# Graph network with message passing, gated update and iterated refinement

A Trainium2 kernel in raw Bass, and a series of changes to it. Each change is traced through the code, then its result is given.

The kernel processes 16 graphs of 512 nodes and 128 channels in a software pipeline, where each step handles layer 1 of graph `b`, layer 0 of graph `c` and the adjacency of graph `d`. pe does the matmuls and transposes into eight PSUM banks, act and dve evacuate those banks and compute the pointwise parts, and pool takes SBUF-only arithmetic such as half of the edge products. Transposed adjacencies sit in two buffers, `adj_t[p]` and `adj_t[q]`, so the buffer that `b` reads is refilled for `d` in the same step. Many fp32 operands are split into high and low parts, and `product` sums three of their matmuls. Ordering across engines and between dependent operations of one engine, pe's in-order matmuls aside, comes from explicit semaphores, most of whose awaited counts are computed from the graph number.

## The inputs

The reference program's inputs, by name, type and shape:

~~~text
x: float32 [16, 512, 128]
adj: float32 [16, 512, 512]
L0_gnn_W: float32 [128, 128]
L0_gnn_b: float32 [128]
L0_ffn_weight: float32 [128, 128]
L0_ffn_bias: float32 [128]
L1_gnn_w_se: float32 [3, 128]
L1_gnn_b_se: float32 [3]
L1_gnn_conv1_w: float32 [128, 128, 1]
L1_gnn_bn1_g: float32 [128]
L1_gnn_bn1_b: float32 [128]
L1_gnn_bn1_m: float32 [128]
L1_gnn_bn1_v: float32 [128]
L1_gnn_conv2_w: float32 [128, 128, 17]
L1_gnn_bn2_g: float32 [128]
L1_gnn_bn2_b: float32 [128]
L1_gnn_bn2_m: float32 [128]
L1_gnn_bn2_v: float32 [128]
L1_gnn_w_msg: float32 [128, 128]
L1_gnn_b_msg: float32 [128]
L1_gnn_w_ih: float32 [384, 256]
L1_gnn_b_ih: float32 [384]
L1_gnn_w_hh: float32 [384, 128]
L1_gnn_b_hh: float32 [384]
L1_ffn_ln_w: float32 [128]
L1_ffn_ln_b: float32 [128]
L1_ffn_W: float32 [128, 128]
L1_ffn_b: float32 [128]
~~~

## The kernel

This version passes the check below. Parts that the changes do not touch are left out, as marked.

~~~python
from contextlib import ExitStack
import concourse.bass as bass
from concourse import mybir
F32 = mybir.dt.float32
BF16 = mybir.dt.bfloat16
F32R = mybir.dt.float32r
I32 = mybir.dt.int32
ALU = mybir.AluOpType
ACT = mybir.ActivationFunctionType
AX_X = mybir.AxisListType.X
P = 128
B, N, C = 16, 512, 128
NT = N // P
TAPS = 17
HALO = TAPS // 2
PHASE = N // 2 + HALO
EDGE = HALO // 2 - 1
INNER = N // 2 + 1
EPS = 1e-5
ITERS = 30
STEP = 0.01
GT = 8
GROUPS = B * NT // GT
GN = GT * P
NSE = 3
QUAD = 32
KD = 3 * QUAD + 3 * NSE
KB = 2 * QUAD + 1
LAG_S = 1
LAG_M = 4
LAG_P = 5
LAG_T = 6
PAIR = 2 * GT
LAG_ROOT = 3
BY_POWER = 4
LINKS = 7
EARLY = 7
SEED_SLOPE = -0.5
SEED = 1593424000.0 - 2.0 ** 31
# ... lines 40 to 42 left out
LESS = [3.0 * share * share for share in (SHARE_0, SHARE_1, SHARE_2)]
def wait(eng, sem, count):
    if not isinstance(count, int) or count > 0:
        eng.wait_ge(sem, count)
def settle(eng, passed):
    eng.sem_inc(passed, 1)
def tiles(ap):
    return ap.rearrange("p (t c) -> p t c", c=C)
def phases(ap):
    return ap.rearrange("p (m s) -> p s m", s=2)
def spread(col, n, width):
    return col.rearrange("p (t o) -> p t o", o=1).broadcast_to([P, n, width])
def build(nc, x, adj, w0, b0, wf, bf, w_se, b_se, conv1_w, bn1, conv2_w, bn2, w_msg, b_msg,
          w_ih, b_ih, w_hh, b_hh, ln_w, ln_b, w1, b1, out):
    with ExitStack() as ctx:
        def sb(name, shape, dt=F32):
            return ctx.enter_context(nc.sbuf_tensor(name, shape, dt))
        def sem(name):
            return ctx.enter_context(nc.semaphore(name))
# ... lines 62 to 74 left out
        def sba(name, shape, dt=F32):
            return phase_a.enter_context(nc.sbuf_tensor(name, shape, dt))
        def split(name, shape):
            return sba(name + "_h", shape, F32R), sba(name + "_l", shape, F32R)
        with ExitStack() as under:
            work = under.enter_context(nc.sbuf_tensor("work", [P, 20 * N], F32))
        sba("work_below", [P, 16 * N])
        edge_l = sba("edge_l", [P, NT, N], F32R)
        def piece(first, count):
            return work[:, first * N:(first + count) * N]
# ... lines 85 to 91 left out
        NSPLIT = TAPS + 10
# ... lines 93 to 127 left out
        with ExitStack() as under:
            emb_f = [[under.enter_context(nc.sbuf_tensor(f"emb_f{w}{k}", [KD, N], F32)) for k in range(2)] for w in range(2)]
            msg_tok = under.enter_context(nc.sbuf_tensor("msg_tok", [P, NT, C], F32))
# ... lines 131 to 135 left out
        with ExitStack() as under:
            n_act = under.enter_context(nc.sbuf_tensor("n_act", [P, N], F32))
# ... lines 138 to 146 left out
        psum = ctx.enter_context(nc.psum_tensor("psum", [P, 8, N], F32))
        bank = [psum[:, i, :] for i in range(8)]
        TURN_A, TURN_B, TURN_X, TOK, CONV, CHAN, DIST_A, DIST_B = range(8)
# ... lines 150 to 152 left out
        VAR = 2
        GUESS = [(1, 3), (0, 4)]
# ... lines 155 to 261 left out
        def graph(b):
            return bass.ds(b * NT, NT)
# ... lines 264 to 266 left out
        def col(v):
            return v.rearrange("(p o) -> p o", o=1)
# ... lines 269 to 272 left out
        EMB_BIAS = [(1, 0, 1.0), (1, 2, 1.0), (3, 2, 1.0), (5, 0, 2.0), (5, 1, 1.0), (7, 1, 1.0)]
        EMB_CONST = [(0, 0, 1.0), (0, 2, 1.0), (1, 1, -1.0), (2, 2, 1.0), (3, 0, 1.0), (3, 1, 1.0),
                     (4, 0, 2.0), (4, 1, 1.0), (5, 2, -1.0), (6, 1, 1.0), (7, 0, 1.0), (7, 2, 1.0)]
        NSMALL = len(small) + 4
# ... lines 277 to 282 left out
        NWEIGHTS = len(weights)
        FILLS = 8
        SUM_FILLS = 2
        sum_nat = [tiles(conv_pre[:]), tiles(n_act[:])]
        def embedding():
            at = 3 * C
            return bank[CONV + (FILLS - 2) % 4][:, at:at + NSE].rearrange("p (q t i) -> p q t i", q=1, t=1) \
                .broadcast_to([P, 4, 3, NSE])
        def parts_se(k):
            return wse[k][:, :, 0:3 * NSE].rearrange("p q (t i) -> p q t i", i=NSE)
# ... lines 293 to 319 left out
        def loaded(c, q):
            return (c + 2 - q) * 16
        def later(b):
            return b is not None and not (isinstance(b, int) and b == 0)
        def exists(b):
            return b is not None and not (isinstance(b, int) and b == B)
        def both(j):
            return j // 2 % 2
        def centred(j):
            return j % 2
        def pairs(i, j):
            return i * (GROUPS // 2) + j // 2 - BY_POWER // 2
        def ends(b, last):
            return isinstance(b, int) and b == last
# ... lines 334 to 374 left out
        def _(pool):
# ... lines 376 to 379 left out
                def pair(c):
                    return bcol[:, c:c + 2]
                count = [0]
                def link(ins):
                    count[0] += 1
                    ins.then_inc(s_chain, 1)
                    pool.wait_ge(s_chain, count[0])
# ... lines 387 to 395 left out
            def rstd(w, n):
                pool.wait_ge(s_stat[w], n + 1)
                settle(pool, s_passed_pool)
                pool.tensor_scalar(ln_ve[:, w, :], ln_stat[:, w, :, 2], 1.0 / C, EPS, ALU.mult, ALU.add).then_inc(s_rs[w], 1)
                pool.wait_ge(s_rs[w], 2 * n + 1)
                pool.tensor_tensor(ln_rs[:, w, :], ln_ve[:, w, :], half_neg[:, 0:NT], ALU.pow).then_inc(s_rs[w], 1)
            def edges(b, p, mt):
                pool.wait_ge(s_exp, 4 * b + mt + 1)
                pool.tensor_tensor(edge[:, mt, :], edge[:, mt, :], adj_t[p][:, mt, :], ALU.mult).then_inc(s_edge_p, 1)
            def edge_low(b, mt):
                pool.wait_ge(s_edge_hi_p, 2 * b + mt // 2 + 1)
                pool.tensor_tensor(edge_l[:, mt, :], edge[:, mt, :], edge_h[:, mt, :].bitcast(F32),
                                   ALU.subtract).then_inc(s_edge_lo_p, 1)
            def msg_low(b):
                pool.wait_ge(s_msg_hi, 2 * b + 2)
                pool.tensor_tensor(msg_l[:], msg_tok[:], msg_h[:].bitcast(F32),
                                   ALU.subtract).then_inc(s_msg_tok, 1)
            def power(j):
                pool.wait_ge(f_v, j + 1)
                half = slice(GT * (j % 2), GT * (j % 2) + GT)
                pool.tensor_tensor(f_rs[:, both(j), half], f_var[:, j, :], half_neg[:, 0:GT], ALU.pow).then_inc(f_pow, 1)
            def centre(j, s):
                pool.wait_ge(f_bn, s + 2)
                two = g_pair[j // 2][:].rearrange("p g n -> p (g n)").rearrange("p (q n) -> p q n", n=N)[:, 0:4:3, :] \
                    .rearrange("p g (t c) -> p g t c", c=C)
                means = f_stat[:].rearrange("p g o t w -> p (g o t) w")[:, :, 1].rearrange("p (q t) -> p q t", t=NT)[:, 4 * j:4 * j + 6:5, :] \
                    .rearrange("p g (t o) -> p g t o", o=1).broadcast_to([P, 2, NT, C])
                pool.tensor_tensor(two, two, means, ALU.subtract).then_inc(f_mean, 1)
            def scale(i, j, s):
                if isinstance(i, int) and i == 0 and j < BY_POWER:
                    pool.wait_ge(f_pow, j + 1)
                else:
                    pool.wait_ge(f_root, pairs(i, j) + 1)
                pool.wait_ge(f_mean, i * (GROUPS // 2) + j // 2 + 1)
# ... lines 430 to 440 left out
            def step(b, p, c, d):
# ... lines 442 to 449 left out
                        even = phases(h_full[:, 2 * k:2 * k + 2 * (EDGE + INNER)])[:, 0, inner]
                        ins = pool.tensor_tensor(diff[:, k, inner], even, odd, ALU.subtract)
                    ins.then_inc(s_diff, 1)
                    pool.wait_ge(s_diff_hi, b + 1)
                    pool.tensor_tensor(diff_s[1][:, :, inner], diff[:, :, inner], diff_s[0][:, :, inner].bitcast(F32),
                                       ALU.subtract).then_inc(s_diff_lo, 1)
                    for w in range(2):
                        pool.wait_ge(s_emb_sg, 2 * b + w + 1)
                        pool.tensor_tensor(emb_f[w][0][:], emb_f[w][0][:], emb_f[w][1][:], ALU.mult).then_inc(s_emb_v, 1)
                if b is None and c is not None:
                    pool.wait_ge(s_wload, 16 * NWEIGHTS)
                    pool.wait_ge(s_xs, 1)
                    for k in range(SUM_FILLS):
                        even, odd = (conv2_nat[:, :, 8 * k + h:8 * k + h + 7:2].rearrange("p i t -> p t i") for h in range(2))
                        pool.tensor_tensor(sum_nat[k], even, odd, ALU.add).then_inc(s_sums, 1)
                if l1:
                    msg_low(b)
                if c is not None:
                    rstd(1, c)
                if b is None:
                    rstd(0, d)
                if b is None and c is not None:
                    vectors()
                if l1:
                    if c is not None:
                        pool.wait_ge(s_norm[1], c + 1)
                    edges(b, p, 0)
                if later(b) and not ends(b, B - 1):
                    rstd(3, b - 1)
                if ends(b, B):
                    power(2)
                    power(3)
                    centre(2, 2)
                if l1:
                    edges(b, p, 2)
                    edge_low(b, 0)
                    edge_low(b, 2)
                if c is not None:
                    rstd(2, c)
                if l1:
                    pool.wait_ge(s_x_conv, 2 * b + 2)
                    wait(pool, s_z_ps, b)
                    pool.tensor_tensor(x_conv[1][:], conv_pre[:], x_conv[0][:].bitcast(F32), ALU.subtract).then_inc(s_x_conv_lo, 1)
                if ends(b, B - 1):
                    rstd(3, b - 1)
                    power(0)
                    centre(0, 0)
                    scale(0, 0, 0)
                    power(1)
                    scale(0, 1, 1)
                if d is not None:
                    if b is not None:
# ... lines 502 to 510 left out
        def _(pe):
            def keep_awake(bk, count):
                for _ in range(count):
                    pe.matmul(bank[bk][:, 0:P], ident[:], ident[:], start=True, stop=True)
# ... lines 515 to 528 left out
            def turn_weights(first, last):
                for f in range(first, last):
                    wait(pe, s_wlow, f - 3)
                    for i in range(4 if f < FILLS - 1 else 3):
                        k = 4 * f + i
                        rows = P
# ... lines 535 to 554 left out
            def w(j):
                return wt[0][:, j, :], wt[1][:, j, :]
            def product(dst, lhs, rhs, start=True, stop=True):
                pe.matmul(dst, lhs[0], rhs[0], start=start, stop=False)
                pe.matmul(dst, lhs[0], rhs[1], start=False, stop=False)
                return pe.matmul(dst, lhs[1], rhs[0], start=False, stop=stop)
            def cut(parts, first, count):
                return parts[0][:, first:first + count], parts[1][:, first:first + count]
            def turn(k, n):
                pe.wait_ge(s_norm[k], n + 1)
                for t in range(NT):
                    m = pe.transpose(bank[TURN_X][:, P * t:P * t + P], xh[:, t, :], ident[:])
                m.then_inc(s_turn[k], 1)
            def tokens(dst, lhs, weight, done):
                for t in range(NT):
                    m = pe.matmul(dst[:, C * t:C * t + C], lhs[:, P * t:P * t + P], w_full[:, weight, :], start=True, stop=True)
                m.then_inc(done, 1)
            def aggregate(q, first, last):
                for mt in range(first, last):
                    m = pe.matmul(bank[TURN_B], xs[:, mt, :], adj_t[q][:, mt, :], start=(mt == 0), stop=(mt == NT - 1))
                return m
            def adj_turn(d, p, mt):
                if mt >= 2:
                    pe.wait_ge(s_adjt_even if mt == 2 else s_adjt_odd, 2 * d + 1)
                bk = bank[TURN_A if mt % 2 == 0 else TURN_B]
                for t in range(NT):
                    m = pe.transpose(bk[:, P * t:P * t + P], adj_in[p][:, t, P * mt:P * mt + P], ident[:])
                m.then_inc(s_adj_turned, 1)
            def step(b, p, c, d):
                q = 1 - p
                l1 = exists(b)
                l0 = c is not None
                def turn_adjacency(first, last):
                    if first == 0:
                        pe.wait_ge(s_in[p], loaded(d, p))
                        if later(b):
                            pe.wait_ge(s_n_pre, b)
                    for mt in range(first, last):
                        adj_turn(d, p, mt)
# ... lines 594 to 626 left out
                if l1:
# ... lines 628 to 631 left out
                    wait(pe, s_x_nmp_lo, b)
                    product(bank[CHAN], w(CONV1), cut(xc_s, 0, N)).then_inc(s_conv1, 1)
                    pe.wait_ge(s_xc, b + 1)
                    pe.wait_ge(s_x2, b + 1)
                    tokens(bank[TOK], xc[p], MSG, s_msg)
                if l0:
# ... lines 638 to 640 left out
                    pe.wait_ge(s_adjt_even, 2 * c + 2)
                    pe.wait_ge(s_adjt_odd, 2 * c + 2)
                    if b is not None:
                        wait(pe, s_gh_n, b)
                    aggregate(q, 0, 2)
                if l1:
# ... lines 647 to 651 left out
                if l1:
                    common()
                if l0:
                    if b is None:
                        pe.wait_ge(s_wfull, 1)
# ... lines 657 to 677 left out
                if d is not None and b is not None:
                    turn_adjacency(0, 2)
                if l0:
                    if b is None:
                        keep_awake(TURN_B, 8)
                    if later(b):
                        pe.wait_ge(s_x3, b)
                    turn(1, c)
                conv2(15, 16)
                dist(2)
                dist(3)
                if l0:
                    if b is None:
                        keep_awake(TURN_B, 3)
                    pe.wait_ge(s_xt[1], c + 1)
                    pe.wait_ge(s_agg_scaled, c + 1)
                    tokens(bank[TOK], xh_t, WF, s_ffn)
                    if b is None:
                        turn_weights(4, FILLS)
                conv2(16, TAPS)
                if d is not None and b is None:
                    if l0:
                        pe.wait_ge(s_rows_read, 1)
                    turn_adjacency(0, 2)
                if l1:
                    x_in = cut(xc_s, 0, N)
                    pe.wait_ge(s_exp, 4 * b + 4)
                    product(bank[DIST_A], w(HH), x_in, stop=False)
                    product(bank[DIST_B], w(HH + 1), x_in, stop=False)
                if d is not None:
                    turn_adjacency(2, NT)
                if l1:
                    pe.wait_ge(s_msg_tok, b + 1)
                    for mt in (1, 0, 3, 2):
                        if mt % 2 == 0:
                            pe.wait_ge(s_edge_lo_p, 2 * b + mt // 2 + 1)
                        else:
                            pe.wait_ge(s_edge_lo_v, 2 * b + mt // 2 + 1)
                        m = product(bank[CHAN], (msg_h[:, mt, :], msg_l[:, mt, :]), (edge_h[:, mt, :], edge_l[:, mt, :]),
                                    start=(mt == 1), stop=(mt == 2))
                    m.then_inc(s_nmp, 1)
                    if d is not None:
                        pe.wait_ge(s_adjt_odd, 2 * d + 2)
                    elif not l0:
                        pe.wait_ge(s_gh_n, b)
                    product(bank[TURN_B], w(HH + 2), x_in).then_inc(s_ghn_ps, 1)
                    x_c, x_n = cut(x_conv, 0, N), cut(x_nmp, 0, N)
                    pe.wait_ge(s_x_conv, 2 * b + 1)
                    pe.wait_ge(s_x_conv_lo, b + 1)
                    product(bank[DIST_A], w(IH), x_c, start=False, stop=False)
                    product(bank[DIST_B], w(IH + 2), x_c, start=False, stop=False)
                if l0:
                    turn(2, c)
                    if b is None:
                        turn_sums()
                if l1:
                    pe.wait_ge(s_x_nmp, b + 1)
                    pe.wait_ge(s_x_nmp_lo, b + 1)
                    product(bank[DIST_A], w(IH + 1), x_n, start=False).then_inc(s_r_ps, 1)
                    if d is not None:
                        pe.wait_ge(s_adjt_even, 2 * d + 2)
                    else:
                        pe.wait_ge(s_n_pre, b)
                    product(bank[TURN_A], w(IH + 4), x_c, stop=False)
                    product(bank[TURN_A], w(IH + 5), x_n, start=False).then_inc(s_gin_ps, 1)
                if l1:
                    product(bank[DIST_B], w(IH + 3), x_n, start=False).then_inc(s_z_ps, 1)
            steps(pe, step)
            def product_group(it, k):
                s = (it - 1) * GROUPS + k
                pe.wait_ge(f_state, s + 1)
                for h in range(2):
                    for t in range(NT):
                        m = pe.matmul(y_ps[k % 2][:, h, C * t:C * t + C], y_all[:, GT * k + NT * h + t, :],
                                      w1c_t[:] if h == centred(k) else w1_t[:], start=(h == centred(k) and t == 0), stop=True, skip_group_check=True)
                    if h == 0 and ends(it, ITERS) and k == GROUPS - 1:
                        m.then_inc(f_half, 1)
                m.then_inc(f_mm, 1)
            def bias_free(it, k):
                if ends(it, 0) or (ends(it, 1) and k == 0):
                    pe.wait_ge(s_x3, B)
                elif ends(it, ITERS) and k > 0:
                    pe.wait_ge(f_out, k)
                else:
                    pe.wait_ge(f_u, it * GROUPS + k)
            def bias(k):
                four = bias1[:, 0:2, :].rearrange("p (o t) c -> p o (t c)", o=1).broadcast_to([KB, 2, 2 * C])
                pe.matmul(y_ps[k % 2][:, 1 - centred(k), :].rearrange("p (o n) -> p o n", o=2), ones_bf[:], four,
                          start=True, stop=False, skip_group_check=True)
            def ones_row(b):
                for t in range(0, NT, 2):
                    pe.matmul(bank[b][:, C * t:C * t + 2 * C], ones_bf[:],
                              bias1[:, 2:4, :].rearrange("p t c -> p (t c)"), start=(t == 0), stop=True,
                              skip_group_check=True)
            def slot(it, k):
# ... lines 773 to 776 left out
                if before is not None:
# ... lines 778 to 781 left out
                    elif ends(i, 0) and j == 1:
                        pe.wait_ge(s_r, B)
                        ones_row(DIST_A)
                    else:
                        pe.wait_ge(f_state, s - 1)
                    pe.wait_ge(f_norm, s + 1)
                for n in range(GT):
                    if before is not None:
                        if n == NT:
                            if ends(i, 0) and j == 0:
                                pe.wait_ge(s_x_nmp_lo, B)
                            else:
                                pe.wait_ge(f_state, s)
                        t = (n + NT * centred(j)) % GT
                        rows = P - 1 if n < NT else P
                        m = pe.transpose(g_ps[j % 2][0:rows, t // NT, P * (t % NT):P * (t % NT) + P],
                                         tiles(h_ring[j % 4])[:, t, 0:rows], ident[:])
# ... lines 799 to 805 left out
        def _(act):
            act.wait_ge(s_wturn0, 1)
            act.activation(w_full[:, W0:W0 + 2, :], tiles(bank[CONV])[:, 0:2, :], ACT.Copy).then_inc(s_wfull, 1)
            def vec(c):
                return bcol[:, c:c + 1]
            def weights_high(first, last):
                for f in range(first, last):
                    act.wait_ge(s_wturn, f + 1)
                    n = min(4, NSPLIT - 4 * f)
                    ins = act.activation(wt[0][:, 4 * f:4 * f + n, :], tiles(bank[CONV + f % 4])[:, 0:n, :], ACT.Copy)
                    if f == FILLS - 2:
                        ins = act.activation(parts_se(0), embedding(), ACT.Copy)
                    ins.then_inc(s_whigh, 1)
                if last < FILLS - 1:
                    return
                act.wait_ge(s_wturn, FILLS)
                act.activation(w1c_t[:], bank[CONV + (FILLS - 1) % 4][:, 2 * C:3 * C], ACT.Copy)
                act.activation(w1_t[:], bank[CONV + (FILLS - 1) % 4][:, 0:C], ACT.Copy)
                act.activation(w_full[:, MSG, :], bank[CONV + (FILLS - 1) % 4][:, C:2 * C], ACT.Copy).then_inc(s_whigh, 1)
                act.wait_ge(s_vectors, 1)
            def sums_high():
                for k in range(SUM_FILLS):
                    act.wait_ge(s_wturn, FILLS + k + 1)
                    act.activation(wsum[0][:, 4 * k:4 * k + 4, :], tiles(bank[DIST_A + k]), ACT.Copy).then_inc(s_whigh, 1)
            def adjt_even(c, q, mt):
                act.wait_ge(s_adj_turned, 4 * c + mt + 1)
                if isinstance(c, int) and c < 2:
                    pass
                else:
                    act.wait_ge(s_edge_p, 2 * (c - 2) + mt // 2 + 1)
                act.activation(adj_t[q][:, mt, :], bank[TURN_A], ACT.Copy).then_inc(s_adjt_even, 1)
            def exp(b, mt):
                act.wait_ge(s_dist, 4 * b + mt + 1)
                wait(act, s_nmp, b)
                act.activation(edge[:, mt, :], bank[DIST_A + mt % 2], ACT.Exp).then_inc(s_exp, 1)
            def edge_high(b, mt):
                if mt % 2 == 0:
                    act.wait_ge(s_edge_p, 2 * b + mt // 2 + 1)
                else:
                    act.wait_ge(s_edge_v, 2 * b + mt // 2 + 1)
                act.activation(edge_h[:, mt, :], edge[:, mt, :], ACT.Copy).then_inc(s_edge_hi_p if mt % 2 == 0 else s_edge_hi_v, 1)
            def silu(j, s):
                act.wait_ge(f_u, s + 1)
                act.activation(g_ring[j], u_ring[j % 2], ACT.Silu).then_inc(f_silu, 1)
            def tanh(it, k):
                if isinstance(it, int) and it == 0:
                    act.wait_ge(s_norm[3], GT // NT * (k + 1))
                    src = y_all[:, GT * k:GT * k + GT, :].rearrange("p t c -> p (t c)")
                else:
                    act.wait_ge(f_mm, (it - 1) * GROUPS + k + 1)
                    src = y_ps[k % 2].rearrange("p h n -> p (h n)")
                wait(act, f_u, it * GROUPS + k - 1)
                act.activation(t_ring[k % 2], src, ACT.Tanh).then_inc(f_tanh, 1)
            def state(j, s):
                act.wait_ge(f_turn, s + 1)
                act.activation(y_all[:, GT * j:GT * j + GT, :].rearrange("p t c -> p (t c)"),
                               g_ps[j % 2].rearrange("p h n -> p (h n)"), ACT.Copy).then_inc(f_state, 1)
            def slot(it, k):
                if not ends(it, ITERS):
                    tanh(it, k)
                before = earlier(it, k, LAG_S)
                if before is not None:
# ... lines 868 to 871 left out
            def candidate(b):
                act.wait_ge(s_n_pre, b)
                wait(act, s_upd, b - 1)
                act.activation(n_act[:], n_pre, ACT.Tanh, bias=vec(BN_)).then_inc(s_n, 1)
            def step(b, p, c, d):
                q = 1 - p
                l1 = exists(b)
                l0 = c is not None
                if l1:
                    act.wait_ge(s_conv1, b + 1)
                    wait(act, s_conv2, b)
                    act.activation(h_full[:, HALO:HALO + N], bank[CHAN], ACT.Relu, bias=vec(SH1), scale=vec(SC1)).then_inc(s_h1, 1)
                    act.activation(h_odd[0][:, EDGE + 1:EDGE + INNER], phases(bank[CHAN])[:, 1, :], ACT.Relu,
                                   bias=vec(SH1), scale=vec(SC1)).then_inc(s_h1, 1)
                    act.wait_ge(s_diff, b + 1)
                    act.activation(diff_s[0][:, :, EDGE:EDGE + INNER], diff[:, :, EDGE:EDGE + INNER], ACT.Copy).then_inc(s_diff_hi, 1)
                    act.wait_ge(s_emb, b + 1)
                    wait(act, s_emb_lo, b)
                    for m in range(2):
                        for k in range(2):
                            j = 4 * m + 2 * k
                            ins = act.activation(emb_f[m][k][:], bank[CHAN][0:KD, :], ACT.Identity,
                                                 bias=emb_vec[:, j + 1:j + 2], scale=emb_vec[:, j:j + 1])
                        ins.then_inc(s_emb_sg, 1)
                        if m == 0 and ends(b, B - 1):
                            candidate(b)
                if later(b) and not ends(b, B - 1):
                    candidate(b)
                if l0:
                    act.wait_ge(s_q, c + 1)
                    wait(act, s_ffn, c)
                    act.activation(xh_t[:], bank[TURN_B], ACT.Copy).then_inc(s_xt[0], 1)
                if ends(b, B):
                    tanh(0, 4)
                    silu(3, 3)
                    tanh(0, 5)
                    state(0, 0)
                    silu(4, 4)
                    tanh(0, 6)
                    silu(5, 5)
                if l1:
                    wait(act, s_dist, 4 * b)
                    for m, emb in enumerate((emb_m, emb_n)):
                        act.wait_ge(s_emb_v, 2 * b + m + 1)
                        act.activation(emb[:], emb_f[m][0][:], ACT.Copy).then_inc(s_emb_hi, 1)
                    act.wait_ge(s_msg_pre, b + 1)
                    wait(act, s_nmp, b)
                    if later(b):
                        act.wait_ge(s_upd, b)
# ... lines 921 to 924 left out
                        silu(0, 0)
                        silu(1, 1)
                    exp(b, 0)
                    exp(b, 1)
                if l0:
                    if b is None:
                        weights_high(0, 4)
                    act.wait_ge(s_turn[1], c + 1)
                    act.wait_ge(s_agg, c + 1)
                    act.activation(xh_t[:], bank[TURN_X], ACT.Copy, bias=1.0).then_inc(s_xt[1], 1)
                    if b is None:
                        weights_high(4, FILLS - 1)
                if l1:
                    exp(b, 2)
                    exp(b, 3)
                    edge_high(b, 0)
                if d is not None:
                    adjt_even(d, p, 0)
                if l1:
                    edge_high(b, 1)
                    edge_high(b, 3)
                    edge_high(b, 2)
                    act.wait_ge(s_conv_pre, b + 1)
                    wait(act, s_z_ps, b)
                    act.activation(x_conv[0][:], conv_pre[:], ACT.Relu, bias=vec(SH2)).then_inc(s_x_conv, 1)
                    act.wait_ge(s_x_conv, 2 * b + 1)
                    act.activation(conv_pre[:], conv_pre[:], ACT.Relu, bias=vec(SH2)).then_inc(s_x_conv, 1)
                if ends(b, B - 1):
                    tanh(0, 2)
                if d is not None:
                    adjt_even(d, p, 2)
                if l1:
                    act.wait_ge(s_nmp, b + 1)
                    act.activation(x_nmp[0][:], bank[CHAN], ACT.Copy).then_inc(s_x_nmp, 1)
                if ends(b, B - 1):
                    tanh(0, 3)
                if l1:
                    act.wait_ge(s_ghn_ps, b + 1)
                    wait(act, s_rh, b)
                    act.activation(gh_n, bank[TURN_B], ACT.Identity, bias=vec(HNB), scale=0.5).then_inc(s_gh_n, 1)
                if ends(b, B - 2):
                    tanh(0, 0)
                    tanh(0, 1)
                if ends(b, B - 1):
                    silu(2, 2)
                if l0:
                    act.wait_ge(s_turn[2], c + 1)
                    if later(b):
                        act.wait_ge(s_x_less_n, b)
                    act.activation(xc[q][:], bank[TURN_X], ACT.Copy).then_inc(s_xc, 1)
                    act.activation(xc_s[0][:], bank[TURN_X], ACT.Copy).then_inc(s_xt[2], 1)
                    if b is None:
                        sums_high()
                if l1:
                    act.wait_ge(s_r_ps, b + 1)
                    act.activation(gate_r, bank[DIST_A], ACT.Tanh, bias=vec(RZB), scale=0.5).then_inc(s_r, 1)
# ... lines 981 to 987 left out
        def _(dve):
            count = [0]
            def link(ins):
                count[0] += 1
                ins.then_inc(s_fold, 1)
                dve.wait_ge(s_fold, count[0])
            def vec(c):
                return bcol[:, c:c + 1]
# ... lines 996 to 1047 left out
            def sums_low():
                for k in range(SUM_FILLS):
                    dve.wait_ge(s_whigh, FILLS + k + 1)
                    dve.tensor_tensor(wsum[1][:, 4 * k:4 * k + 4, :], tiles(bank[DIST_A + k]),
                                      wsum[0][:, 4 * k:4 * k + 4, :].bitcast(F32), ALU.subtract).then_inc(s_wlow, 1)
            def take_rows():
                dve.wait_ge(s_rows, 1)
                dve.tensor_copy(emb_vec[:], bank[TURN_A][0:KD, 2 * C:2 * C + 16].rearrange("p (j o) -> p j o", o=2)[:, :, 0])
                dve.tensor_copy(part_f[:, 0, :], bank[TURN_A][0:KB, 0:C]).then_inc(s_rows_read, 1)
# ... lines 1057 to 1071 left out
            def x_graph(b):
                return x_tok[:, graph(b), :]
            def stats(w, n):
                settle(dve, s_passed_dve)
                for t in range(0, NT, 2):
                    ins = dve.bn_stats(ln_stat[:, w, t:t + 2, :].rearrange("p t v -> p (t v)"),
                                       x_tok[:, bass.ds(n * NT + t, 2), :].rearrange("p t c -> p c t"))
                ins.then_inc(s_stat[w], 1)
            def degree_sums(d, p):
                dve.wait_ge(s_in[p], loaded(d, p))
                wait(dve, s_dinv, 2 * d)
                dve.tensor_reduce(deg[:], adj_in[p], AX_X, ALU.add).then_inc(s_deg, 1)
            def degree(d, p):
                degree_sums(d, p)
                degree_parts(d)
# ... lines 1087 to 1091 left out
            def norm(w, n):
                dve.wait_ge(s_rs[w], 2 * n + 2)
                if w == 0:
                    wait(dve, s_turn[2], n)
                elif w == 1:
                    dve.wait_ge(s_xs, n + 1)
                    wait(dve, s_diff_lo, n)
                elif w == 2:
                    dve.wait_ge(s_turn[1], n + 1)
                for t in range(NT):
                    dst = xh[:, t:t + 1, :] if w < 3 else y_all[:, bass.ds(n * NT + t, 1), :]
                    ins = dve.tensor_scalar(dst, x_tok[:, bass.ds(n * NT + t, 1), :], ln_stat[:, w, t, 1:2],
                                            ln_rs[:, w, t:t + 1], ALU.subtract, ALU.mult)
                ins.then_inc(s_norm[w], 1)
            def adjt_odd(c, q, mt):
                dve.wait_ge(s_adj_turned, 4 * c + mt + 1)
                if not (isinstance(c, int) and c < 2):
                    dve.wait_ge(s_edge_v, 2 * (c - 2) + mt // 2 + 1)
                dve.tensor_copy(adj_t[q][:, mt, :], bank[TURN_B]).then_inc(s_adjt_odd, 1)
            def edges(b, p, mt):
                dve.wait_ge(s_exp, 4 * b + mt + 1)
                dve.tensor_tensor(edge[:, mt, :], edge[:, mt, :], adj_t[p][:, mt, :], ALU.mult).then_inc(s_edge_v, 1)
            def edge_low(b, mt):
                dve.wait_ge(s_edge_hi_v, 2 * b + mt // 2 + 1)
                dve.tensor_tensor(edge_l[:, mt, :], edge[:, mt, :], edge_h[:, mt, :].bitcast(F32),
                                  ALU.subtract).then_inc(s_edge_lo_v, 1)
            def statistics_of(j, s, q):
                if q == 0:
                    dve.wait_ge(f_silu, s + 1)
                two = g_ring[j][:, 2 * C * q:2 * C * q + 2 * C].rearrange("p (o c) -> p c o", o=2)
                ins = dve.bn_stats(f_stat[:, j, 0, 2 * q:2 * q + 2, :].rearrange("p t w -> p (t w)"), two)
                if q == GT // 2 - 1:
                    ins.then_inc(f_bn, 1)
            def statistics(j, s):
                for q in range(GT // 2):
                    statistics_of(j, s, q)
            def scaled_sum(it, k):
# ... lines 1129 to 1131 left out
                wait(dve, f_silu, s - 1)
                if isinstance(it, int) and it == 0:
                    src = y_all[:, group, :].rearrange("p t c -> p (t c)")
                else:
                    src = y_ps[k % 2].rearrange("p h n -> p (h n)")
                dve.scalar_tensor_tensor(out=u_ring[k % 2], in0=t_ring[k % 2], scalar=STEP, in1=src,
                                         op0=ALU.mult, op1=ALU.add).then_inc(f_u, 1)
            def last_half(h):
                part = slice(B * NT - GT + NT * h, B * NT - GT + NT * h + NT)
                dve.tensor_tensor(y_all[:, part, :], x_tok[:, part, :],
                                  y_ps[(GROUPS - 1) % 2][:, h, :].rearrange("p (t c) -> p t c", c=C), ALU.add).then_inc(f_out_half, 1)
# ... lines 1143 to 1153 left out
            def variance(j):
                dve.wait_ge(f_bn, j + 1)
                squares = f_stat[:, j, :, :, 2].rearrange("p o t -> p t o")
                dve.tensor_reduce(f_var[:, j, :], squares, AX_X, ALU.add).then_inc(f_v, 1)
            def twice(v):
                return v.rearrange("p (w t) -> p w t", w=1).broadcast_to([P, 2, PAIR])
            def guess(n):
                return root[:, GUESS[n][0]:GUESS[n][1] + 1:GUESS[n][1] - GUESS[n][0], :]
            def share(n, done):
                rows = root[:, GUESS[n][0]:GUESS[n][1] + 1:VAR - GUESS[n][0], :].rearrange("p w t -> p t w")
                dve.wait_ge(f_link, done)
                dve.tensor_reduce(f_share[:], rows, AX_X, ALU.mult).then_inc(f_link, 1)
            def better(n, less, done):
                dve.wait_ge(f_link, done)
                dve.scalar_tensor_tensor(out=guess(1 - n), in0=twice(f_share[:]), scalar=less,
                                         in1=twice(root[:, GUESS[n][0], :]), op0=ALU.subtract, op1=ALU.mult).then_inc(f_link, 1)
# ... lines 1170 to 1211 left out
            def conv_sum(b):
                dve.wait_ge(s_conv2, b + 1)
                dve.wait_ge(s_common_read, b + 1)
                dve.scalar_tensor_tensor(out=phases(conv_pre[:]), in0=bank[CONV].rearrange("p (s m) -> p s m", s=2),
                                         scalar=vec(SC2), in1=phases(conv_pre[:]), op0=ALU.mult,
                                         op1=ALU.add).then_inc(s_conv_pre, 1)
            def step(b, p, c, d):
# ... lines 1219 to 1239 left out
                if l1:
                    dve.wait_ge(s_msg, b + 1)
                    wait(dve, s_nmp, b)
                    dve.tensor_tensor(msg_tok[:], tiles(bank[TOK]),
                                      bmsg_row[:].rearrange("p (o c) -> p o c", o=1).broadcast_to([P, NT, C]),
# ... lines 1245 to 1247 left out
                if later(b):
                    dve.wait_ge(s_r, b)
                    dve.wait_ge(s_gh_n, b)
                    wait(dve, s_n, b - 1)
                    dve.scalar_tensor_tensor(out=n_pre, in0=gate_r, scalar=1.0, in1=gh_n,
# ... lines 1253 to 1270 left out
                if l1:
                    dve.wait_ge(s_common, b + 1)
                    wait(dve, s_x_conv_lo, b)
                    dve.scalar_tensor_tensor(out=phases(conv_pre[:]),
                                             in0=bank[TURN_X][:, 0:N // 2].rearrange("p (s m) -> p s m", s=1).broadcast_to([P, 2, N // 2]),
                                             scalar=vec(SC2), in1=phases(xc[p][:]), op0=ALU.mult,
                                             op1=ALU.add).then_inc(s_common_read, 1)
                if l0:
                    dve.wait_ge(s_agg, c + 1)
                    dve.tensor_tensor(agg_tok[:], tiles(bank[TOK]), spread(dinv[:], NT, C), ALU.mult).then_inc(s_agg_scaled, 1)
# ... lines 1281 to 1293 left out
                if later(b):
                    dve.wait_ge(s_back, b)
                    dve.tensor_tensor(x_graph(b - 1), x_graph(b - 1), tiles(bank[TURN_X]), ALU.add).then_inc(s_x3, 1)
                if l0:
                    norm(1, c)
                    if b is None:
                        degree_parts(d)
                        stats(0, d)
                        weights_low(0, 4)
                        take_rows()
                if ends(b, B - 1):
                    dve.wait_ge(s_x3, b)
                    stats(3, b - 1)
                    statistics(0, 0)
                    conv_sum(b)
                if l1:
                    edges(b, p, 1)
                if d is not None and l1:
                    adjt_odd(d, p, 1)
                if later(b) and not ends(b, B - 1):
                    dve.wait_ge(s_x3, b)
                    stats(3, b - 1)
                if l1:
                    edges(b, p, 3)
                if l0:
                    dve.wait_ge(s_ffn, c + 1)
                    dve.tensor_tensor(x_graph(c), x_graph(c), tiles(bank[TOK]), ALU.add).then_inc(s_x2, 1)
                    dve.wait_ge(s_x2, c + 1)
                    stats(2, c)
                if d is not None and not l1:
                    adjt_odd(d, p, 1)
                if l1:
                    edge_low(b, 1)
                if l1 and not ends(b, B - 1):
                    conv_sum(b)
                if l1:
                    edge_low(b, 3)
                if ends(b, B - 1):
                    statistics(1, 1)
                    scaled_sum(0, 2)
                if ends(b, B):
                    variance(2)
                    statistics(3, 3)
                if later(b) and not ends(b, B - 1):
                    norm(3, b - 1)
                if ends(b, B):
                    scaled_sum(0, 5)
                    variance(3)
                    statistics(4, 4)
                    scaled_sum(0, 6)
                    statistics(5, 5)
                if l0 and b is None:
                    weights_low(4, 6)
                    norm(2, c)
                    weights_low(6, 7)
                if d is not None:
                    adjt_odd(d, p, 3)
                if l0 and b is not None:
                    norm(2, c)
                if d is not None and b is not None:
                    stats(0, d)
                if l1:
                    dve.wait_ge(s_x_nmp, b + 1)
                    wait(dve, s_z_ps, b)
                    dve.tensor_tensor(x_nmp[1][:], bank[CHAN], x_nmp[0][:].bitcast(F32), ALU.subtract).then_inc(s_x_nmp_lo, 1)
                if ends(b, B - 2):
                    scaled_sum(0, 0)
                    scaled_sum(0, 1)
                if ends(b, B - 1):
# ... lines 1363 to 1365 left out
                    statistics(2, 2)
                if l0:
                    dve.wait_ge(s_xt[2], c + 1)
                    dve.tensor_tensor(xc_s[1][:], xc[q][:], xc_s[0][:].bitcast(F32), ALU.subtract).then_inc(s_xl, 1)
                if d is not None:
                    norm(0, d)
                    if b is None and l0:
                        ready()
                        sums_low()
            steps(dve, step)
            slots(dve, slot)
_INS = ['x', 'adj', 'L0_gnn_W', 'L0_gnn_b', 'L0_ffn_weight', 'L0_ffn_bias', 'L1_gnn_w_se', 'L1_gnn_b_se',
# ... lines 1378 to 1381 left out
def kernel(**inputs):
# ... lines 1383 to 1388 left out
    for name in _INS:
        a = _np.ascontiguousarray(inputs[name])
        arrays[f"in_{name}_dram"] = a
        aps[name] = nc.dram_tensor(f"in_{name}_dram", a.shape, _mybir.dt.from_np(a.dtype), kind="ExternalInput").ap()
    out = nc.dram_tensor("out_0_dram", inputs['x'].shape, _mybir.dt.float32, kind="ExternalOutput").ap()
# ... lines 1394 to 1402 left out
~~~

## The check

Each version is built for the chip and then run in the instruction-level simulator with its race detector on. The run must end, and the outputs must be finite and agree with the reference within bounds. A version can fail by a data race (a PSUM bank conflict among them), a semaphore race, a deadlock, NaN or inf, wrong values, a read of memory that it has not written, or a refusal by the build. The simulator fills memory that was never written with NaN and refuses most reads of bytes that still belong to an earlier tile.

## Change 1, to the kernel above

~~~diff
--- before.py
+++ after.py
@@ -699,14 +699,18 @@
                     if l0:
                         pe.wait_ge(s_rows_read, 1)
                     turn_adjacency(0, 2)
+                if d is not None:
+                    turn_adjacency(2, NT)
                 if l1:
                     x_in = cut(xc_s, 0, N)
                     pe.wait_ge(s_exp, 4 * b + 4)
                     product(bank[DIST_A], w(HH), x_in, stop=False)
                     product(bank[DIST_B], w(HH + 1), x_in, stop=False)
-                if d is not None:
-                    turn_adjacency(2, NT)
-                if l1:
+                    if d is not None:
+                        pe.wait_ge(s_adjt_odd, 2 * d + 2)
+                    elif not l0:
+                        pe.wait_ge(s_gh_n, b)
+                    product(bank[TURN_B], w(HH + 2), x_in).then_inc(s_ghn_ps, 1)
                     pe.wait_ge(s_msg_tok, b + 1)
                     for mt in (1, 0, 3, 2):
                         if mt % 2 == 0:
@@ -716,11 +720,6 @@
                         m = product(bank[CHAN], (msg_h[:, mt, :], msg_l[:, mt, :]), (edge_h[:, mt, :], edge_l[:, mt, :]),
                                     start=(mt == 1), stop=(mt == 2))
                     m.then_inc(s_nmp, 1)
-                    if d is not None:
-                        pe.wait_ge(s_adjt_odd, 2 * d + 2)
-                    elif not l0:
-                        pe.wait_ge(s_gh_n, b)
-                    product(bank[TURN_B], w(HH + 2), x_in).then_inc(s_ghn_ps, 1)
                     x_c, x_n = cut(x_conv, 0, N), cut(x_nmp, 0, N)
                     pe.wait_ge(s_x_conv, 2 * b + 1)
                     pe.wait_ge(s_x_conv_lo, b + 1)
@@ -829,10 +828,8 @@
                     act.activation(wsum[0][:, 4 * k:4 * k + 4, :], tiles(bank[DIST_A + k]), ACT.Copy).then_inc(s_whigh, 1)
             def adjt_even(c, q, mt):
                 act.wait_ge(s_adj_turned, 4 * c + mt + 1)
-                if isinstance(c, int) and c < 2:
-                    pass
-                else:
-                    act.wait_ge(s_edge_p, 2 * (c - 2) + mt // 2 + 1)
+                wait(act, s_edge_p, 2 * (c - 1))
+                wait(act, s_edge_v, 2 * (c - 1))
                 act.activation(adj_t[q][:, mt, :], bank[TURN_A], ACT.Copy).then_inc(s_adjt_even, 1)
             def exp(b, mt):
                 act.wait_ge(s_dist, 4 * b + mt + 1)
@@ -937,12 +934,12 @@
                 if l1:
                     exp(b, 2)
                     exp(b, 3)
+                    edge_high(b, 1)
                     edge_high(b, 0)
+                    edge_high(b, 3)
                 if d is not None:
                     adjt_even(d, p, 0)
                 if l1:
-                    edge_high(b, 1)
-                    edge_high(b, 3)
                     edge_high(b, 2)
                     act.wait_ge(s_conv_pre, b + 1)
                     wait(act, s_z_ps, b)
@@ -951,13 +948,13 @@
                     act.activation(conv_pre[:], conv_pre[:], ACT.Relu, bias=vec(SH2)).then_inc(s_x_conv, 1)
                 if ends(b, B - 1):
                     tanh(0, 2)
-                if d is not None:
-                    adjt_even(d, p, 2)
                 if l1:
                     act.wait_ge(s_nmp, b + 1)
                     act.activation(x_nmp[0][:], bank[CHAN], ACT.Copy).then_inc(s_x_nmp, 1)
                 if ends(b, B - 1):
                     tanh(0, 3)
+                if d is not None:
+                    adjt_even(d, p, 2)
                 if l1:
                     act.wait_ge(s_ghn_ps, b + 1)
                     wait(act, s_rh, b)
@@ -1105,8 +1102,7 @@
                 ins.then_inc(s_norm[w], 1)
             def adjt_odd(c, q, mt):
                 dve.wait_ge(s_adj_turned, 4 * c + mt + 1)
-                if not (isinstance(c, int) and c < 2):
-                    dve.wait_ge(s_edge_v, 2 * (c - 2) + mt // 2 + 1)
+                wait(dve, s_edge_p, 2 * (c - 1))
                 dve.tensor_copy(adj_t[q][:, mt, :], bank[TURN_B]).then_inc(s_adjt_odd, 1)
             def edges(b, p, mt):
                 dve.wait_ge(s_exp, 4 * b + mt + 1)
@@ -1308,22 +1304,19 @@
                     conv_sum(b)
                 if l1:
                     edges(b, p, 1)
-                if d is not None and l1:
-                    adjt_odd(d, p, 1)
                 if later(b) and not ends(b, B - 1):
                     dve.wait_ge(s_x3, b)
                     stats(3, b - 1)
                 if l1:
                     edges(b, p, 3)
+                    edge_low(b, 1)
                 if l0:
                     dve.wait_ge(s_ffn, c + 1)
                     dve.tensor_tensor(x_graph(c), x_graph(c), tiles(bank[TOK]), ALU.add).then_inc(s_x2, 1)
                     dve.wait_ge(s_x2, c + 1)
                     stats(2, c)
-                if d is not None and not l1:
+                if d is not None:
                     adjt_odd(d, p, 1)
-                if l1:
-                    edge_low(b, 1)
                 if l1 and not ends(b, B - 1):
                     conv_sum(b)
                 if l1:
~~~

The change moves the later adjacency turns ahead of the `HH` products and the `HH + 2` product ahead of the `s_nmp` products on pe, reorders act and dve to match, and gives `adjt_even` and `adjt_odd` new edge waits. Two things are to be checked: whether the waits among pe, act and dve from `turn_adjacency(2, NT)` to `s_nmp` form no cycle, and whether `edges` finishes reading `adj_t[p]` before `adjt_odd` overwrites it.

pe's `turn_adjacency(2, NT)` needs `s_adjt_even` and `s_adjt_odd` at `2 * d + 1`. Act's `adjt_even(d, p, 0)` follows `exp(b, 3)`, fed by pe's earlier `dist(3)`, and needs all four `edges`; `stats(3, b - 1)`, which pool's `rstd(3, b - 1)` awaits before tile 2, precedes `adjt_odd` on dve. `adjt_odd(d, p, 1)` follows `edge_low(b, 1)` and `s_ffn`, supplied by act's earlier `edge_high(b, 1)` and pe's earlier `tokens`. `adjt_odd(d, p, 3)` then gives the `2 * d + 2` that `HH + 2` awaits. Act issues `edge_high(b, 2)`, which pool's last `edge_low` needs, before waiting on `s_nmp`. pe asks for `s_adjt_even` at `2 * d + 2` only after `s_nmp`. No wait points back.

dve's `edges(b, p, 1)` and `edges(b, p, 3)` raise `s_edge_v` to `2b + 1` and `2b + 2`. Act's `edge_high` awaits those counts before raising `s_edge_hi_v`, and dve's `edge_low` awaits that. `edge_low(b, 1)` now precedes `adjt_odd(d, p, 1)`, and `edge_low(b, 3)` precedes `adjt_odd(d, p, 3)`, so each read has completed before its overwrite.

Verdict: it passes the check.

Result: the version passed the check.

## Change 2, on top of change 1

~~~diff
--- before.py
+++ after.py
@@ -948,9 +948,6 @@
                     act.activation(conv_pre[:], conv_pre[:], ACT.Relu, bias=vec(SH2)).then_inc(s_x_conv, 1)
                 if ends(b, B - 1):
                     tanh(0, 2)
-                if l1:
-                    act.wait_ge(s_nmp, b + 1)
-                    act.activation(x_nmp[0][:], bank[CHAN], ACT.Copy).then_inc(s_x_nmp, 1)
                 if ends(b, B - 1):
                     tanh(0, 3)
                 if d is not None:
@@ -959,6 +956,8 @@
                     act.wait_ge(s_ghn_ps, b + 1)
                     wait(act, s_rh, b)
                     act.activation(gh_n, bank[TURN_B], ACT.Identity, bias=vec(HNB), scale=0.5).then_inc(s_gh_n, 1)
+                    act.wait_ge(s_nmp, b + 1)
+                    act.activation(x_nmp[0][:], bank[CHAN], ACT.Copy).then_inc(s_x_nmp, 1)
                 if ends(b, B - 2):
                     tanh(0, 0)
                     tanh(0, 1)
~~~

The change moves act's copy of `bank[CHAN]` into `x_nmp[0]`, with its wait on `s_nmp`, from before `tanh(0, 3)` and `adjt_even(d, p, 2)` to after the `gh_n` activation. Two things are to be checked: whether `s_ghn_ps` and `s_rh` can reach act's counts without the current graph's `s_x_nmp`, and whether `bank[CHAN]` keeps the aggregated messages until act and dve have read it.

`act.wait_ge(s_ghn_ps, b + 1)` counts pe's `HH + 2` product. In the version it starts from, pe issues it ahead of the `s_nmp` products; where `d` exists it awaits `s_adjt_odd` at `2 * d + 2`, raised by `adjt_odd(d, p, 3)`, which dve issues ahead of `dve.wait_ge(s_x_nmp, b + 1)`. `wait(act, s_rh, b)` asks for `b`, one for each of graphs 0 to `b - 1`, and dve's read of the old `gh_n` also stands ahead of that wait. `adjt_even(d, p, 2)` needs `s_adj_turned` at `4 * d + 3`, given before `s_nmp`. None of these counts needs the current `s_x_nmp`.

Act reads `bank[CHAN]` after `s_nmp` reaches `b + 1`; dve reads it after `s_x_nmp` reaches `b + 1` and then raises `s_x_nmp_lo`. Between `s_nmp` and `pe.wait_ge(s_x_nmp_lo, b + 1)` pe writes only `DIST_A`, `DIST_B` and `TURN_X`, and the next `CONV1` product follows that wait. `wait(act, s_z_ps, b)` still precedes the copy, so earlier reads of `x_nmp[0]` have ended. Both readers see the messages.

Verdict: it passes the check.

Result: the version passed the check.

## Change 3, to the kernel above

~~~diff
--- before.py
+++ after.py
@@ -1105,8 +1105,6 @@
                 ins.then_inc(s_norm[w], 1)
             def adjt_odd(c, q, mt):
                 dve.wait_ge(s_adj_turned, 4 * c + mt + 1)
-                if not (isinstance(c, int) and c < 2):
-                    dve.wait_ge(s_edge_v, 2 * (c - 2) + mt // 2 + 1)
                 dve.tensor_copy(adj_t[q][:, mt, :], bank[TURN_B]).then_inc(s_adjt_odd, 1)
             def edges(b, p, mt):
                 dve.wait_ge(s_exp, 4 * b + mt + 1)
~~~

The change removes from `adjt_odd` the wait on `s_edge_v`, leaving `s_adj_turned` as the only wait before dve copies `bank[TURN_B]` into `adj_t[q]`. Two things are to be checked: whether dve's read of `adj_t[p][:, mt, :]` in `edges` is ordered before that overwrite, and whether `s_adj_turned` orders pe's earlier `aggregate` reads of the same buffer before it.

In dve's step, `edges(b, p, 1)` multiplies by `adj_t[p][:, mt, :]` and raises `s_edge_v`. The next call is `adjt_odd(d, p, 1)`, which writes those same bytes. The removed `2 * (c - 2)` identifies the reader as graph `d - 2`, so the first pair is `b = 0` and `d = 2`. The remaining wait is `s_adj_turned` at `4 * 2 + 1 + 1 = 10`. pe raises it in `turn_adjacency(0, 2)`, after `s_in[p]` and, for a later `b`, `s_n_pre`; neither follows `s_edge_v`. `edge_low(b, 1)`, which would follow `s_edge_v` through act, comes later on dve. The Trainium skill's VectorE page says the drain between ops is no data-visibility fence, so with no semaphore left between them the race detector counts the write as unordered behind the read.

pe's `aggregate` reads of this buffer belong to the preceding step, when graph `b` was `c`. The TensorE page states that matmuls complete in program order, and the transposes that raise `s_adj_turned` come later in that order. Those reads are covered; dve's own read is not, and the copy races with it.

Verdict: it fails with a data race.

Result: the version failed with a data race.

~~~text
RaceCondition: Single-core race (core 0)
WRITE(work) without proper synchronization with prior op READ(work) which is DVE instruction #130, but this WRITE is only synchronized with DVE instructions through #125.
Prior Instruction I-4050 : DVE TensorTensor wait:S[s_exp]>=2 out=[dt.float32@work_set+8704:[[10240, 128], [1, 512]]] in=[dt.float32@work_set+8704:[[10240, 128], [1, 512]], dt.float32@work_set+4608:[[10240, 128], [1, 512]]] op=AluOpType.mult  update:S[s_edge_v]++1
Current Instruction I-4052 : DVE TensorCopy wait:S[s_adj_turned]>=10 out=[dt.float32@work_set+4608:[[10240, 128], [1, 512]]] in=[dt.float32@psum_set+512:[[4096, 128], [1, 512]]]  update:S[s_adjt_odd]++1
~~~

## Change 4, to the kernel above

~~~diff
--- before.py
+++ after.py
@@ -958,6 +958,8 @@
                     act.activation(x_nmp[0][:], bank[CHAN], ACT.Copy).then_inc(s_x_nmp, 1)
                 if ends(b, B - 1):
                     tanh(0, 3)
+                if d is not None:
+                    adjt_even(d, p, 2)
                 if l1:
                     act.wait_ge(s_ghn_ps, b + 1)
                     wait(act, s_rh, b)
@@ -1105,8 +1107,7 @@
                 ins.then_inc(s_norm[w], 1)
             def adjt_odd(c, q, mt):
                 dve.wait_ge(s_adj_turned, 4 * c + mt + 1)
-                if not (isinstance(c, int) and c < 2):
-                    dve.wait_ge(s_edge_v, 2 * (c - 2) + mt // 2 + 1)
+                wait(dve, s_edge_p, 2 * (c - 1))
                 dve.tensor_copy(adj_t[q][:, mt, :], bank[TURN_B]).then_inc(s_adjt_odd, 1)
             def edges(b, p, mt):
                 dve.wait_ge(s_exp, 4 * b + mt + 1)
~~~

The change adds a call of `adjt_even(d, p, 2)` on act after `tanh(0, 3)`, and makes `adjt_odd` wait on `s_edge_p` at `2 * (c - 1)` in place of `s_edge_v`. Two things are to be checked: whether dve's `edges` reads of `adj_t` are ordered before the copy in `adjt_odd`, and whether `s_adjt_even` advances per graph as pe's waits assume.

On dve, `edges(b, p, 1)` reads `adj_t[p][:, 1, :]` and raises `s_edge_v`; `adjt_odd(d, p, 1)` follows at once and overwrites those bytes. Its new wait counts pool's tiles 0 and 2, and pool's `edges` never awaits `s_edge_v`. That overwrite is unordered, a fault that first needs `b = 0` with `d = 2`.

Each `adjt_even` call adds 1 to `s_adjt_even`, and pe's `2 * d + 1` and `2 * d + 2` assume two per graph. Now there are three, so graph 0 alone supplies the 3 that graph 1's tile 2 turn awaits.

The doubled call breaks earlier still. At `d = 0`, `b` is None, so the `l1` and `ends` blocks between the two `adjt_even(d, p, 2)` calls vanish. With `c < 2` the edge wait is `pass`, and both calls await only `s_adj_turned` at `4 * 0 + 2 + 1 = 3`, already met for the second. Both write `adj_t[q][:, mt, :]` at tile 2. The Trainium skill's ScalarE page says back-to-back ACTIVATEs overlap, so nothing orders the two writes, and this precedes any `edges`.

Verdict: it fails with a data race.

Result: the version failed with a data race.

~~~text
RaceCondition: Single-core race (core 0)
WRITE(work) without proper synchronization with prior op WRITE(work) which is Activation instruction #3, but this WRITE is only synchronized with Activation instructions through #2.
Prior Instruction I-3022 : ACT Activation wait:S[s_adj_turned]>=3 out=[dt.float32@work_set+5120:[[10240, 128], [1, 512]]] in=[dt.float32@psum_set:[[4096, 128], [1, 512]], 0, 1, 0] func=ActivationFunctionType.Copy  update:S[s_adjt_even]++1
Current Instruction I-3024 : ACT Activation wait:S[s_adj_turned]>=3 out=[dt.float32@work_set+5120:[[10240, 128], [1, 512]]] in=[dt.float32@psum_set:[[4096, 128], [1, 512]], 0, 1, 0] func=ActivationFunctionType.Copy  update:S[s_adjt_even]++1
~~~
